# A decoder layer with gated attention, cross-attention and feed-forward block

A Trainium2 kernel in raw Bass, and a series of changes to it. Each change is traced through the code, then its result is given.

The kernel handles eight batch rows of 256 tokens as a software pipeline: one `step(p, a, b, c)` projects row `p`, computes the first attention for row `a` and the second for row `b`, and finishes row `c`. The sync queue issues the loads and stores, the Tensor engine multiplies into eight PSUM banks, the Scalar and Vector engines evacuate these, and they and the GpSimd engine scale and normalise. Many operands are split into an F32R upper part and an F32R lower part, and the lower part is often placed over the bytes of its source, as `Wv2[1]` is over `Wv` inside `W2`. The gate logits go through `forget(n)`, which alternates between banks 7 and 4, and a feed-forward loop over four tiles of 512 tokens comes last. Semaphores alone order the engines; each wait names a running count of increments.

## The inputs

The reference program's inputs, by name, type and shape:

~~~text
x: float32 [8, 256, 256]
ctx_1024: float32 [8, 256, 256]
L0_attn_Wq: float32 [256, 256]
L0_attn_Wk: float32 [256, 256]
L0_attn_Wv: float32 [256, 256]
L0_attn_Wf: float32 [256, 256]
L0_attn_g_norm_w: float32 [64]
L0_attn_Wo: float32 [256, 256]
L0_xattn_W_Q: float32 [16, 256, 16]
L0_xattn_W_K: float32 [16, 256, 16]
L0_xattn_W_V: float32 [16, 256, 16]
L0_xattn_g_w: float32 [256, 256]
L0_xattn_g_b: float32 [256]
L0_xattn_out_w: float32 [256, 256]
L0_xattn_out_b: float32 [256]
L0_ffn_w1: float32 [256, 1024]
L0_ffn_b1: float32 [1024]
L0_ffn_w2: float32 [1024, 256]
L0_ffn_b2: float32 [256]
~~~

## The kernel

This version passes the check below. Parts that the changes do not touch are left out, as marked.

~~~python
import numpy as np
import concourse.bass as bass
from concourse import mybir
from concourse.alu_op_type import AluOpType as ALU
F32, F32R = mybir.dt.float32, mybir.dt.float32r
ACT = mybir.ActivationFunctionType
AX = mybir.AxisListType
B, T, D = 8, 256, 256
P = 128
NC = T // P
KK = D // P
HA, MA = 4, 64
HB, EB = 16, 16
F = 1024
NF = F // P
TT = 512
NT = B * T // TT
EPS = 1e-5
BIG = 1e30
PACK = T * KK
def decoder_kernel(nc, x_tok, x_feat, c_feat, wq, wk, wv, wf, gcol, wo, rq, rk, rv, gw, gb, ow, ob,
                   w1, b1, w2, b2, ident, mask, decay_w, rope, parity, state_mask, out):
    place = {}
    def sb(name, shape):
        place[name] = (nc.sbuf_base + 31) // 32 * 32
        return nc.alloc_sbuf_tensor(name, shape, F32)
    def over(name, shape, dtype, at, start=0):
        return nc.alloc_sbuf_tensor_at(name, shape, dtype, offset=place[at] + 4 * start)
    def sem(name):
        return nc.alloc_semaphore(name)
    def halves(ap):
        return ap.rearrange("p (c d) -> p c d", c=NC)
    W2 = sb("W2", [P, NF, D])
    Wq, Wk, Wv, Wf = (W2[:, 2 * n:2 * n + 2, :] for n in range(4))
    def split_weight(name, at, start=0):
        return (nc.alloc_sbuf_tensor(name + "h", [P, KK, D], F32R), over(name + "l", [P, KK, D], F32R, at, start))
    Wo, Gcol = sb("Wo", [P, KK, D]), sb("Gcol", [P, 1])
    RQ, RK, RV, GW, OW = (sb(n, [P, KK, D]) for n in ("RQ", "RK", "RV", "GW", "OW"))
    Wq2, Wk2, Wv2 = (split_weight(w, "W2", n * PACK) for n, w in enumerate(("Wq", "Wk", "Wv")))
    Wo2, RQ2, RK2, RV2, GW2, OW2 = (split_weight(w, w) for w in ("Wo", "RQ", "RK", "RV", "GW", "OW"))
    GB, OB, B2 = sb("GB", [P, D]), sb("OB", [P, D]), sb("B2", [P, D])
# ... lines 42 to 54 left out
    def split_tile(name, at=None):
        lower = over(name + "l", [P, KK, T], F32R, at) if at else nc.alloc_sbuf_tensor(name + "l", [P, KK, T], F32R)
        return nc.alloc_sbuf_tensor(name + "h", [P, KK, T], F32R), lower
    xTp, thq, thk = sb("xTp", [P, KK, T]), sb("thq", [P, PACK]), sb("thk", [P, PACK])
    xTp2 = split_tile("xTp", "xTp")
    kTs, qTs, vs = sb("kTs", [P, PACK]), sb("qTs", [P, PACK]), sb("vs", [P, PACK])
    work_a = sb("work_a", [P, 12 * PACK])
# ... lines 62 to 67 left out
    PT = Sm
# ... lines 69 to 86 left out
    NR = 8
    RS = 3
    Sb = work_c[:, 7 * PACK:10 * PACK].rearrange("p (n x) -> p n x", n=RS)
    rsq = gz
    rvar, rr = sb("rvar", [P, NC * HB]), sb("rr", [P, NC * HB])
    rnm, rgT = sb("rnm", [P, PACK]), split_tile("rgT")
    rg = rnm
    yB, x2 = x1b, sb("x2", [P, NC, D])
    xT = [halves(qc), halves(qs)]
    az = kc, ks
    bnB, mvB, rsB = sb("bnB", [P, NC, 6]), sb("mvB", [P, NC, 2]), sb("rsB", [P, NC])
    W1 = sb("W1", [P, KK, F])
    W1h, W2h = over("W1h", [P, KK, F], F32R, "work_a"), over("W2h", [P, NF, D], F32R, "work_a", 4 * PACK)
    W1l, W2l = over("W1l", [P, KK, F], F32R, "W1"), over("W2l", [P, NF, D], F32R, "W2")
    x2Th, x2Tl = over("x2Th", [P, B, PACK], F32R, "work_b"), over("x2Tl", [P, B, PACK], F32R, "f_all")
    HR = 4
    hid = over("hid", [P, HR, TT], F32, "work_a", 8 * PACK)
    hidh, hidl = (over(name, [P, HR, TT], F32R, "work_c", n * HR * TT) for n, name in enumerate(("hidh", "hidl")))
    x2b = over("x2b", [P, 4, D], F32, "work_c", 8 * PACK)
    yF, xo = (over(name, [P, 4, D], F32, "work_b", (B + 2 * n) * PACK) for n, name in enumerate(("yF", "xo")))
    bnF, mvF, rsF = sb("bnF", [P, 4, 6]), sb("mvF", [P, 4, 2]), sb("rsF", [P, 4])
    bank = [nc.alloc_psum_tensor(f"bank{n}", [P, 512], F32) for n in range(8)]
    s_w_loop0, s_w_qkv, s_w_a, s_w_b, s_w_f = sem("w_loop0"), sem("w_qkv"), sem("w_a"), sem("w_b"), sem("w_f")
    s_xT = [sem("xT_even"), sem("xT_odd")]
    s_xTp = sem("xTp_in")
    s_xres, s_cT, s_out = sem("xres_in"), sem("cT_in"), sem("out_stored")
    s_half, s_wo, s_rvm, s_rv = sem("half"), sem("wo_scaled"), sem("rv_mean"), sem("rv_centred")
    s_pwh, s_pwl = sem("weights_upper"), sem("weights_lower")
    s_xph, s_xpl, s_cTh, s_cTl = sem("xTp_upper"), sem("xTp_lower"), sem("cT_upper"), sem("cT_lower")
    s_onTh, s_x1Th, s_rgTh = sem("onT_upper"), sem("x1T_upper"), sem("rgT_upper")
    s_Vp0 = sem("value_windows_cleared")
    s_qp, s_kp, s_vp, s_zp = sem("q_psum"), sem("k_psum"), sem("v_psum"), sem("z_psum")
    s_thq, s_thk, s_v, s_az, s_e = sem("q_tanh"), sem("k_tanh"), sem("v_kept"), sem("z_abs"), sem("z_exp")
    s_q, s_k, s_mz, s_ln, s_f = sem("q_kept"), sem("k_kept"), sem("z_min"), sem("z_ln"), sem("f_kept")
    s_ex, s_sg = sem("gate_exp"), sem("slot_gain")
    s_Ep, s_E01p, s_eq, s_ek, s_ex01 = sem("E_psum"), sem("E01_psum"), sem("e_query"), sem("e_key"), sem("e_next")
    s_kb, s_kb01 = sem("key_gain"), sem("key_gain_next")
    s_Sp, s_Sm = sem("S_psum"), sem("S_masked")
    s_kbTp, s_kbT = sem("kbT_psum"), sem("kbT")
    s_Lp, s_lg, s_mx, s_lc, s_pe = sem("L_psum"), sem("logits"), sem("logit_max"), sem("logits_shifted"), sem("p_exp")
    s_Z, s_zz, s_pa, s_paTp, s_paT = sem("p_sum"), sem("p_sum_sq"), sem("p_decayed"), sem("paT_psum"), sem("paT")
# ... lines 128 to 150 left out
    def logit_bank(n):
        return bank[(7, 4)[n % 2]]
    def heads(ap, h):
        return ap.rearrange("p (g e) -> p g e", g=NC * h)
    def per_head(stat, h, e):
        return stat.unsqueeze(2).to_broadcast([P, NC * h, e])
    def after(eng, semaphore, count):
        if not isinstance(count, int) or count > 0:
            eng.wait_ge(semaphore, count)
    def rows(count):
        return min(count, B) if isinstance(count, int) else count
    def quarters(ap, n):
        return ap.rearrange("p (h t) -> p h t", h=n)
# ... lines 164 to 166 left out
    def wide(b, c, hh):
        o = c * D + hh * MA
        return bank[b][:, o:o + P]
    def used(b):
        return bank[b].ap().rearrange("p (q m) -> p q m", q=4)[:, :, 0:MA]
    def packed(ap):
        return ap.rearrange("p (q m) -> p q m", q=4)
    def both_chunks(row_bias):
        return row_bias.unsqueeze(1).to_broadcast([P, NC, D])
    def swapped(ap):
        return ap.rearrange("p (n two) -> p n two", two=2)[:, :, ::-1]
    block = nc.Block()
    with block:
        @block.sync
        def _(sp):
            sp.dma_start(Wf, wf).then_inc(s_w_loop0, 16)
            def load_xT(n):
                if n >= 2:
                    sp.wait_ge(s_zp, n - 1)
                sp.dma_start(xT[n % 2][:], x_feat[n]).then_inc(s_xT[n % 2], 16)
            load_xT(0)
            load_xT(1)
            sp.dma_start(xTp[:], x_feat[0]).then_inc(s_xTp, 16)
            for w, src in ((Wv, wv), (Wq, wq), (Wk, wk)):
                sp.dma_start(w, src).then_inc(s_w_qkv, 16)
            load_xT(2)
            load_xT(3)
            for w, src in ((DecayW, decay_w), (Mask, mask), (Ident, ident), (Wo, wo), (Gcol, gcol)):
                sp.dma_start(w[:], src).then_inc(s_w_a, 16)
            sp.dma_start(xres[:], x_tok[0]).then_inc(s_xres, 16)
            sp.dma_start(cT[:], c_feat[0]).then_inc(s_cT, 16)
            sp.wait_ge(s_kp, 1)
            sp.dma_start(xTp[:], x_feat[1]).then_inc(s_xTp, 16)
            for w, src in ((RV, rv), (OW, ow), (RQ, rq), (RK, rk), (GW, gw), (GB, gb), (OB, ob),
                           (Rope, rope), (Parity, parity), (StateMask, state_mask)):
                sp.dma_start(w[:], src).then_inc(s_w_b, 16)
            for n in range(4, B):
                load_xT(n)
            for w, src in ((W1, w1), (B1, b1), (B2, b2)):
                sp.dma_start(w[:], src).then_inc(s_w_f, 16)
            def load_rows(i):
                sp.wait_ge(s_kp, i)
                sp.dma_start(xTp[:], x_feat[i]).then_inc(s_xTp, 16)
                sp.wait_ge(s_yA, i - 1)
                sp.dma_start(xres[:], x_tok[i - 1]).then_inc(s_xres, 16)
                sp.wait_ge(s_bvp, i - 1)
                sp.dma_start(cT[:], c_feat[i - 1]).then_inc(s_cT, 16)
            with sp.Fori(2, B) as i:
                load_rows(i)
            sp.wait_ge(s_yA, B - 1)
            sp.dma_start(xres[:], x_tok[B - 1]).then_inc(s_xres, 16)
            sp.wait_ge(s_bvp, B - 1)
            sp.dma_start(cT[:], c_feat[B - 1]).then_inc(s_cT, 16)
            sp.wait_ge(s_kp, B)
            sp.dma_start(W2[:], w2).then_inc(s_w_f, 16)
            with sp.Fori(0, NT) as n:
                sp.wait_ge(s_xo, 4 * n + 4)
                sp.dma_start(out[n], xo[:]).then_inc(s_out, 16)
            sp.wait_ge(s_out, 16 * NT)
        @block.tensor
        def _(pe):
            mm, tr = nc.tensor.matmul, nc.tensor.transpose
            def forget(n):
                pe.wait_ge(s_xT[n % 2], 16 * (n // 2 + 1))
                if n >= 2:
                    pe.wait_ge(s_mz, n - 1)
                    pe.wait_ge(s_az, n - 1)
                for c in range(NC):
                    for kk in range(KK):
                        last = mm(logit_bank(n)[:, c * D:(c + 1) * D], xT[n % 2][:, kk, c * P:(c + 1) * P], Wf[:, kk, :],
                                  start=kk == 0, stop=kk == KK - 1)
                last.then_inc(s_zp, 1)
            pe.wait_ge(s_w_loop0, 16)
            forget(0)
            forget(1)
            def three_passes(a, b):
                return [(u, w, kk) for kk in range(KK) for u, w in ((a[0], b[0]), (a[0], b[1]), (a[1], b[0]))]
            def p_v(i):
                pe.wait_ge(s_xpl, i + 1)
                after(pe, s_Sb, NR * (i - 2) + 6)
                project(bank[6], xTp2, Wv2, s_vp)
            def p_qk(i, b, w, done, n):
                after(pe, s_Sb, NR * (i - 2) + n)
                for g in range(KK):
                    for m, (w_part, x_part, kk) in enumerate(three_passes(w, xTp2)):
                        last = mm(bank[b][:, g * T:(g + 1) * T], w_part[:, kk, g * P:(g + 1) * P], x_part[:, kk, :],
                                  start=m == 0, stop=m == 3 * KK - 1)
                last.then_inc(done, 1)
            def a_decay(i):
                pe.wait_ge(s_f, i + 1)
                after(pe, s_on, 2 * i)
                mm(bank[0][:, 0:D], DecayW[:, 0, :], f_all[:, i, 0:D], start=True, stop=True)
                mm(bank[0][:, D:2 * D], DecayW[:, 0, :], f_all[:, i, D:2 * D], start=True, stop=True).then_inc(s_Ep, 1)
                mm(bank[1][:, 0:D], DecayW[:, 1, :], f_all[:, i, 0:D], start=True, stop=False)
                mm(bank[1][:, 0:D], DecayW[:, 2, :], f_all[:, i, D:2 * D], start=False, stop=True).then_inc(s_E01p, 1)
            def a_scores(i):
                pe.wait_ge(s_k, i + 1)
                pe.wait_ge(s_q, i + 1)
                after(pe, s_onT, i)
                after(pe, s_yA, i)
                for g in range(KK):
# ... lines 268 to 279 left out
                last.then_inc(s_Sp, 1)
            def transposes(dst, src, ready, count, done, chunk_major=True):
                pe.wait_ge(ready, count)
                for g in range(KK):
                    for c in range(NC):
                        o = (g * NC + c) * P
                        i = c * D + g * P if chunk_major else o
                        last = tr(dst[:, o:o + P], src[:, i:i + P], Ident[:])
                last.then_inc(done, 1)
            def a_kbT(i):
                pe.wait_ge(s_Sm, 4 * i + 4)
                transposes(bank[0], kb, s_kb, i + 1, s_kbTp)
# ... lines 292 to 302 left out
            def a_paT(i):
                after(pe, s_kxT, i)
                transposes(bank[1], pa, s_pa, i + 1, s_paTp, chunk_major=False)
            def a_weights(i):
# ... lines 307 to 313 left out
                last.then_inc(s_PTp, 1)
            def a_state(i):
                pe.wait_ge(s_kbT, i + 1)
                pe.wait_ge(s_v, i + 1)
                for g in range(KK):
                    last = mm(bank[0][:, g * P:(g + 1) * P], kb01[:, g * P:(g + 1) * P], vs[:, g * P:(g + 1) * P],
                              start=True, stop=True)
                last.then_inc(s_Hvp, 1)
# ... lines 322 to 333 left out
            def project(dst, srcT, w, done):
                for c in range(NC):
                    for m, (x_part, w_part, kk) in enumerate(three_passes(srcT, w)):
                        last = mm(dst[:, c * D:(c + 1) * D], x_part[:, kk, c * P:(c + 1) * P], w_part[:, kk, :],
                                  start=m == 0, stop=m == 3 * KK - 1)
                last.then_inc(done, 1)
            def a_onT(i):
                transposes(bank[2], on, s_on, 2 * i + 2, s_onTp, chunk_major=False)
            def a_project(i):
                pe.wait_ge(s_onT, i + 1)
                pe.wait_ge(s_pwl, 4)
                project(bank[3], onT, Wo2, s_Yp)
            def b_k(i):
                pe.wait_ge(s_cTl, i + 1)
                pe.wait_ge(s_v, rows(i + 2))
                project(bank[6], cT2, RK2, s_bkp)
            def b_x1T(i):
                pe.wait_ge(s_k, rows(i + 2))
                transposes(bank[5], x1.ap().rearrange("p c d -> p (c d)"), s_x1, NC * (i + 1), s_x1Tp)
            def b_qg(i):
                pe.wait_ge(s_x1T, i + 1)
                project(bank[5], x1T, RQ2, s_bqp)
                pe.wait_ge(s_kcs, i + 1)
                project(bank[6], x1T, GW2, s_bgp)
            def b_v(i):
                after(pe, s_rnm, i)
                project(bank[7], cT2, RV2, s_bvp)
            def b_kxT(i):
                transposes(bank[1], kx, s_kx, i + 1, s_kxTp)
            def b_qxT(i):
                transposes(bank[5], qx, s_qx, i + 1, s_qxTp)
            def b_state(i):
                pe.wait_ge(s_vb, i + 1)
                for g in range(KK):
                    last = mm(bank[7][:, g * P:(g + 1) * P], kx[:, g * P:(g + 1) * P], vb[:, g * P:(g + 1) * P],
                              start=True, stop=True)
                last.then_inc(s_Stp, 1)
# ... lines 371 to 383 left out
            def b_sum(i, n):
                c, j = n // 4, n % 4
                pe.wait_ge(s_Sb, NR * i + n + 1)
                if n == 0:
                    pe.wait_ge(s_St, i + 1)
                    for g in range(KK):
                        mm(bank[7][:, D + g * P:D + (g + 1) * P], qxT[:, g, :], St[:, g, :], start=g == 0, stop=False,
                           skip_group_check=True)
                for g in range(KK):
                    for par in range(2):
                        h = 2 * j + par
                        last = mm(bank[7][:, c * D + g * P:c * D + (g + 1) * P],
                                  Sb[:, n % RS, (2 * g + par) * P:(2 * g + par + 1) * P],
                                  Vp[:, c * KK + g, h * P:(h + 1) * P], start=False, stop=True, skip_group_check=True)
                last.then_inc(s_ret, 1)
            def b_rgT(i, b=4):
                pe.wait_ge(s_q, rows(i + 3))
                transposes(bank[b], rg, s_rg, i + 1, s_rgTp)
            def b_project(i, b=4):
                pe.wait_ge(s_rgT, i + 1)
                project(bank[b], rgT, OW2, s_Y2p)
            def b_x2T(i, b=0):
                pe.wait_ge(s_Hv, rows(i + 3))
                transposes(bank[b], x2.ap().rearrange("p c d -> p (c d)"), s_x2, NC * (i + 1), s_x2Tp)
            def step(p, a, b, c, gates=False):
# ... lines 409 to 414 left out
                    b_x1T(b)
                    b_k(b)
                if a is not None:
                    a_kbT(a)
                if gates:
                    forget(3)
                if a is not None:
                    a_logits(a)
                if gates:
                    forget(4)
                    forget(5)
                if b is not None:
                    b_kxT(b)
                if c is not None:
                    b_rgT(c)
                if b is not None:
                    b_qg(b)
                    b_v(b)
                if c is not None:
                    b_project(c)
                if b is not None:
                    b_qxT(b)
                if a is not None:
                    a_state(a)
                if b is not None:
                    b_state(b)
                if a is not None:
                    a_paT(a)
                if b is not None:
                    for n in range(RS):
                        b_scores(b, n)
                    b_sum(b, 0)
                    b_scores(b, 3)
                if c is not None:
                    b_x2T(c)
                if a is not None:
                    a_weights(a)
                if gates:
                    forget(6)
                if b is not None:
                    b_sum(b, 1)
                    b_scores(b, 4)
# ... lines 457 to 466 left out
                if gates:
                    forget(7)
                    pe.wait_ge(s_mz, B)
                    pe.wait_ge(s_az, B)
                if p is not None:
                    p_v(p)
                if a is not None:
                    a_onT(a)
                if b is not None:
                    b_sum(b, 6)
                if p is not None:
                    p_qk(p, 4, Wq2, s_qp, 7)
                if a is not None:
                    a_project(a)
                if b is not None:
                    b_sum(b, 7)
                if p is not None:
                    p_qk(p, 5, Wk2, s_kp, 8)
            pe.wait_ge(s_az, 2)
            pe.wait_ge(s_mz, 2)
            pe.wait_ge(s_pwl, 3)
            step(0, None, None, None)
            pe.wait_ge(s_w_a, 5 * 16)
            step(1, 0, None, None, gates=True)
            pe.wait_ge(s_pwl, 9)
            step(2, 1, 0, None)
            with pe.Fori(3, B) as i:
                step(i, i - 1, i - 2, i - 3)
            step(None, B - 1, B - 2, B - 3)
            step(None, None, B - 1, B - 2)
            xh, xl = (x.rearrange("p (n r) x -> p n r x", r=2) for x in (x2Th, x2Tl))
            def ffn_up(n, f):
                passes = [(w, x, kk) for kk in range(KK) for w, x in ((W1h, xh), (W1h, xl), (W1l, xh))]
                for m, (w, x, kk) in enumerate(passes):
                    last = mm(bank[f % HR].ap().rearrange("p (r t) -> p r t", r=2), w[:, kk, f * P:(f + 1) * P],
                              x[:, n, :, kk * T:(kk + 1) * T],
                              start=m == 0, stop=m == len(passes) - 1)
                last.then_inc(s_hp, 1)
            def ffn_down(n, f):
# ... lines 506 to 508 left out
                for t in range(4):
                    for m, (h, w) in enumerate(((hidh, W2h), (hidh, W2l), (hidl, W2h))):
                        last = mm(bank[4 + t // 2][:, (t % 2) * D:(t % 2 + 1) * D], h[:, f % HR, t * P:(t + 1) * P], w[:, f, :],
                                  start=f == 0 and t % 2 == 0 and m == 0, stop=f == NF - 1 and m == 2, skip_group_check=True)
                last.then_inc(s_hused, 1)
            def ffn(n, last_row=None):
# ... lines 515 to 517 left out
                for f in range(NF):
# ... lines 519 to 522 left out
                    ffn_down(n, f)
                    if last_row is not None and f == 2:
                        b_rgT(last_row, 6)
                    if last_row is not None and f == 4:
                        b_project(last_row, 6)
                    if last_row is not None and f == 7:
                        b_x2T(last_row, 7)
            pe.wait_ge(s_wl, 2)
            pe.wait_ge(s_x2T, B - 1)
            ffn(0, last_row=B - 1)
            with pe.Fori(1, NT) as n:
                ffn(n)
        @block.scalar
        def _(act):
            activation = nc.scalar.activation
            def split_upper(dst, src, done):
                activation(dst, src, ACT.Copy).then_inc(done, 1)
            def forget(n):
                act.wait_ge(s_zp, n + 1)
                if n >= 2:
                    act.wait_ge(s_e, n - 1)
                activation(az[n % 2], logit_bank(n)[:], ACT.Abs).then_inc(s_az, 1)
                act.wait_ge(s_az, n + 1)
                activation(e_all[:, n, :], az[n % 2], ACT.Exp, scale=-1.0).then_inc(s_e, 1)
            def forget_ln(n0, n1):
                act.wait_ge(s_e, n1)
                activation(e_all[:, n0:n1, :], e_all[:, n0:n1, :], ACT.Ln, bias=1.0).then_inc(s_ln, n1 - n0)
            forget(0)
            forget(1)
            forget_ln(0, 2)
            act.wait_ge(s_w_qkv, 3 * 16)
            for w2, w in ((Wv2, Wv), (Wq2, Wq), (Wk2, Wk)):
                split_upper(w2[0][:], w, s_pwh)
            act.wait_ge(s_xTp, 16)
            split_upper(xTp2[0][:], xTp[:], s_xph)
            def split_c(i):
                act.wait_ge(s_cT, 16 * (i + 1))
                split_upper(cT2[0][:], cT[:], s_cTh)
            def p_split(i):
                if isinstance(i, int) and i == 0:
                    return
                act.wait_ge(s_xTp, 16 * (i + 1))
                split_upper(xTp2[0][:], xTp[:], s_xph)
            def p_v(i):
                act.wait_ge(s_vp, i + 1)
                after(act, s_Op, i)
                activation(vs[:], bank[6][:], ACT.Copy).then_inc(s_v, 1)
            def p_tanh(i, b, ready, th, done, used_by):
                act.wait_ge(ready, i + 1)
                after(act, used_by, i)
                activation(th[:], bank[b][:], ACT.Tanh, scale=0.5).then_inc(done, 1)
            def a_gains(i):
                act.wait_ge(s_f, i + 1)
# ... lines 576 to 585 left out
            def a_kbT(i):
                act.wait_ge(s_kbTp, i + 1)
                after(act, s_PTp, i)
                activation(kbT.rearrange("p g c t -> p (g c t)"), bank[0][:], ACT.Copy).then_inc(s_kbT, 1)
            def a_exp(i):
                act.wait_ge(s_lc, i + 1)
                after(act, s_onTp, i)
                activation(pe_x[:], lg[:], ACT.Exp, scale=1.0 / 32.0).then_inc(s_pe, 1)
            def a_state(i):
                act.wait_ge(s_Hvp, i + 1)
                after(act, s_Op, i)
                for hh in range(2):
                    r = slice(64 * hh, 64 * hh + 64)
                    last = activation(Hv[r, :].rearrange("p (g m) -> p g m", g=KK)[:, :, 64 * hh:64 * hh + 64],
                                      bank[0][r, 0:D].rearrange("p (g m) -> p g m", g=KK)[:, :, 64 * hh:64 * hh + 64], ACT.Copy)
                last.then_inc(s_Hv, 1)
            def a_paT(i):
                act.wait_ge(s_paTp, i + 1)
                activation(paT.rearrange("p g c t -> p (g c t)"), bank[1][:], ACT.Copy).then_inc(s_paT, 1)
# ... lines 605 to 609 left out
            def a_onT(i):
                act.wait_ge(s_onTp, i + 1)
                after(act, s_Yp, i)
                split_upper(onT[0].ap().rearrange("p k t -> p (k t)"), bank[2][:], s_onTh)
            def b_x1T(i):
                act.wait_ge(s_x1Tp, i + 1)
                after(act, s_bgp, i)
                split_upper(x1T[0].ap().rearrange("p k t -> p (k t)"), bank[5][:], s_x1Th)
            def b_v(i):
                act.wait_ge(s_bvp, i + 1)
                after(act, s_ret, NR * i)
                activation(vb[:], bank[7][:, 0:D], ACT.Copy)
                activation(Vp.rearrange("p a (h w) -> p a h w", w=P + EB)[:, :, :, 0:EB],
                           bank[7].ap().rearrange("p (a h e) -> p a h e", a=NC * KK, e=EB), ACT.Copy).then_inc(s_vb, 1)
# ... lines 624 to 627 left out
            def b_kxT(i):
                act.wait_ge(s_kxTp, i + 1)
                activation(kxT.rearrange("p g c t -> p (g c t)"), bank[1][:], ACT.Copy).then_inc(s_kxT, 1)
            def b_qxT(i):
                act.wait_ge(s_qxTp, i + 1)
                qp = bank[5].ap().rearrange("p (g c t) -> p (g c) t", g=KK, c=NC)
                for par in range(2):
                    activation(qxP[:, :, :, par, :].rearrange("p g c t -> p (g c) t"), qp, ACT.Copy,
                               scale=Parity[:, par:par + 1])
                activation(qxT[:], bank[5].ap().rearrange("p (g c t) -> p g c t", g=KK, c=NC)[:, :, 1, :],
                           ACT.Copy).then_inc(s_qxP, 1)
# ... lines 639 to 642 left out
            def b_rgT(i, b=4):
                act.wait_ge(s_rgTp, i + 1)
                after(act, s_Y2p, i)
                split_upper(rgT[0].ap().rearrange("p k t -> p (k t)"), bank[b][:], s_rgTh)
            def b_x2T(i, b=0):
                act.wait_ge(s_x2Tp, i + 1)
                activation(x2T_all[:, i, :], bank[b][:], ACT.Copy).then_inc(s_x2T, 1)
            def split_weights():
                act.wait_ge(s_wo, 1)
                act.wait_ge(s_w_b, 10 * 16)
                act.wait_ge(s_rv, 1)
                for w2, w in ((Wo2, Wo), (RK2, RK), (RQ2, RQ), (GW2, GW), (RV2, RV), (OW2, OW)):
                    split_upper(w2[0][:], w[:], s_pwh)
            def split_ffn_weights():
                act.wait_ge(s_w_f, 4 * 16)
                act.wait_ge(s_Yp, B)
                split_upper(W1h[:], W1[:], s_wh)
                split_upper(W2h[:], W2[:], s_wh)
            def step(p, a, b, c, setup=False, ffn_weights=False):
                if a is not None:
                    a_gains(a)
                if setup:
                    forget(2)
                if b is not None:
                    b_x1T(b)
                if a is not None:
                    a_kbT(a)
                if setup:
                    forget(3)
                if b is not None:
                    b_kxT(b)
                if c is not None:
                    b_rgT(c)
                if a is not None:
                    a_exp(a)
                if setup:
                    forget(4)
                    forget(5)
                if b is not None:
                    b_v(b)
                    b_gate(b)
                    b_qxT(b)
                if a is not None:
                    a_state(a)
                    a_paT(a)
                if setup:
                    forget(6)
                    split_weights()
                if ffn_weights:
                    split_ffn_weights()
                if c is not None:
                    b_x2T(c)
                if p is not None:
                    p_split(p)
                if a is not None:
                    split_c(a)
                    a_square(a)
                if setup:
                    forget(7)
                    forget_ln(2, B)
                if p is not None:
                    p_v(p)
                if a is not None:
                    a_onT(a)
                if p is not None:
                    p_tanh(p, 4, s_qp, thq, s_thq, s_q)
                if b is not None:
                    b_square(b)
                if p is not None:
                    p_tanh(p, 5, s_kp, thk, s_thk, s_k)
# ... lines 713 to 721 left out
            def split_x2(n):
                for r in range(2):
                    act.wait_ge(s_x2T, 2 * n + r + 1)
                    split_upper(x2Th[:, 2 * n + r, :], x2T_all[:, 2 * n + r, :], s_xh)
            def ffn(n, last_row=None):
                for f in range(NF):
                    if last_row is not None and f == 6:
                        b_rgT(last_row, 6)
                    if f == 5 and not (isinstance(n, int) and n == NT - 1):
                        split_x2(n + 1)
                    act.wait_ge(s_hp, NF * n + f + 1)
# ... lines 733 to 747 left out
        def _(dve):
            v = nc.vector
            def split_lower(dst, src, upper, ready, count, done):
                dve.wait_ge(ready, count)
                v.tensor_tensor(dst, src, upper.bitcast(F32), ALU.subtract).then_inc(done, 1)
            def split_bank(parts, b, ready, i, done):
                split_lower(parts[1].ap().rearrange("p k t -> p (k t)"), bank[b][:],
                            parts[0].ap().rearrange("p k t -> p (k t)"), ready, i + 1, done)
            def forget(n):
                dve.wait_ge(s_az, n + 1)
                v.tensor_scalar(f_all[:, n, :], logit_bank(n)[:], 0.0, None, ALU.min).then_inc(s_mz, 1)
            def p_swish(i, b, th, ready, dst, done):
                dve.wait_ge(ready, i + 1)
                after(dve, s_Sp, 2 * i)
                v.scalar_tensor_tensor(dst[:], th[:], 1.0, bank[b][:], ALU.add, ALU.mult).then_inc(done, 1)
            for tile, value in ((Hv, 0.0), (Half, -0.5), (One, 1.0), (Eps, EPS), (EpsA, MA * EPS), (EpsB, EB * EPS)):
                dve.memset(tile[:], value).then_inc(s_half, 1)
            forget(0)
            forget(1)
            dve.wait_ge(s_mz, 2)
            dve.wait_ge(s_ln, 2)
            v.tensor_tensor(f_all[:, 0:2, :], f_all[:, 0:2, :], e_all[:, 0:2, :], ALU.subtract).then_inc(s_f, 2)
            for n, (w2, w) in enumerate(((Wv2, Wv), (Wq2, Wq), (Wk2, Wk))):
                split_lower(w2[1][:], w, w2[0][:], s_pwh, n + 1, s_pwl)
            def layer_norm_stats(i, y, bn, mv, s_y, s_bn, s_mv, tiles, counts=1):
                dve.wait_ge(s_y, counts * (i + 1))
                for c in range(tiles):
                    v.bn_stats(bn[:, c, :], y[:, c, :]).then_inc(s_bn, 1)
                for c in range(tiles):
                    dve.wait_ge(s_bn, tiles * i + c + 1)
                    dve.nop(nofuse=True)
                    v.bn_aggr(mv[:, c, :], bn[:, c, :]).then_inc(s_mv, 1)
            def layer_norm_apply(i, y, mv, rs, s_rs, tiles, dst, s_dst):
                dve.wait_ge(s_rs, i + 1)
                for c in range(tiles):
                    v.tensor_scalar(dst[:, c, :], y[:, c, :], mv[:, c, 0:1], rs[:, c:c + 1], ALU.subtract, ALU.mult)\
                        .then_inc(s_dst, 1)
            def a_keys(i):
                dve.wait_ge(s_ex, i + 1)
                v.tensor_scalar(ex[:], ex[:], -1.0, 1.0, ALU.mult, ALU.add).then_inc(s_sg, 1)
                dve.wait_ge(s_ek, i + 1)
                dve.wait_ge(s_sg, i + 1)
# ... lines 790 to 794 left out
            def a_mask(i):
                after(dve, s_Op, i)
                for n, b in enumerate((2, 3)):
                    dve.wait_ge(s_Sp, 2 * i + 1)
                    v.tensor_tensor(quarters(Sm[:, n, :], 2), quarters(bank[b][:], 2), mask_two, ALU.mult).then_inc(s_Sm, 1)
# ... lines 800 to 839 left out
            def a_x1(i):
                after(dve, s_x1b, i)
                layer_norm_apply(i, yA, mvA, rsA, s_rsA, NC, x1, s_x1)
            def b_rope(i, src, s_ready, c_out, s_out, kind, s_done, *s_used):
                dve.wait_ge(s_ready, i + 1)
                for s in s_used:
                    after(dve, s, i)
                v.tensor_tensor(c_out, bank[src][:], Rope[:, 2 * kind].rearrange("p c d -> p (c d)"), ALU.mult)
                v.tensor_tensor(s_out.rearrange("p (n two) -> p n two", two=2), swapped(bank[src][:]),
                                Rope[:, 2 * kind + 1].rearrange("p c (n two) -> p (c n) two", two=2), ALU.mult)\
                    .then_inc(s_done, 1)
            def b_gate(i):
                dve.wait_ge(s_bgp, i + 1)
                v.tensor_tensor(halves(gz[:]), halves(bank[6][:]), both_chunks(GB[:]), ALU.add).then_inc(s_gz, 1)
            def b_gate2(i):
                dve.wait_ge(s_gt, i + 1)
                v.scalar_tensor_tensor(gate[:], gt[:], 1.0, gz[:], ALU.add, ALU.mult).then_inc(s_gate, 1)
            def b_state(i):
                dve.wait_ge(s_Stp, i + 1)
                v.tensor_tensor(St.ap().rearrange("p g d -> p (g d)"), bank[7][:, 0:D],
                                StateMask.ap().rearrange("p g d -> p (g d)"), ALU.mult).then_inc(s_St, 1)
# ... lines 861 to 885 left out
            def scale_weights():
                dve.wait_ge(s_w_a, 5 * 16)
                v.tensor_scalar(Wo[:], Wo[:], Gcol[:, 0:1], MA ** 0.5, ALU.mult, ALU.mult).then_inc(s_wo, 1)
                dve.wait_ge(s_w_b, 10 * 16)
                v.tensor_scalar(OW[:], OW[:], 0.5 * EB ** 0.5, None, ALU.mult)
                rv_heads = RV.ap().rearrange("p k (h e) -> p (k h) e", e=EB)
# ... lines 892 to 897 left out
            def split_weights():
                for n, (w2, w) in enumerate(((Wo2, Wo), (RK2, RK), (RQ2, RQ), (GW2, GW), (RV2, RV), (OW2, OW))):
                    split_lower(w2[1][:], w[:], w2[0][:], s_pwh, n + 4, s_pwl)
            def step(p, a, b, c, setup=False):
                if a is not None:
# ... lines 903 to 974 left out
            def split_x2(n):
                for r in range(2):
                    split_lower(x2Tl[:, 2 * n + r, :], x2T_all[:, 2 * n + r, :], x2Th[:, 2 * n + r, :],
                                s_xh, 2 * n + r + 1, s_xl)
            def ffn(n, last_row=None):
                first, last = (isinstance(n, int) and n == m for m in (0, NT - 1))
                for f in range(NF):
                    if f == 2 and not first:
                        layer_norm_stats(n - 1, yF, bnF, mvF, s_yF, s_bnF, s_mvF, 4, counts=4)
                    if f == 4 and not first:
                        layer_norm_apply(n - 1, yF, mvF, rsF, s_rsF, 4, xo, s_xo)
                    if f == 2 and last_row is not None:
                        b_gated(last_row)
                    if f == 6 and last_row is not None:
                        split_bank(rgT, 6, s_rgTh, last_row, s_rgT)
                    if f == 6 and not last:
                        split_x2(n + 1)
                    after(dve, s_hused, NF * n + f + 1 - HR)
                    split_lower(hidl[:, f % HR, :], hid[:, f % HR, :], hidh[:, f % HR, :], s_hh, NF * n + f + 1, s_hl)
                if last_row is not None:
                    b_residual(last_row, 6)
# ... lines 996 to 1011 left out
        def _(pool):
            g = nc.gpsimd
            def rstd(dst, var, eps, n, s_mid, s_done, i):
                g.tensor_tensor(dst, var, eps[:].to_broadcast([P, n]), ALU.add).then_inc(s_mid, 1)
                pool.wait_ge(s_mid, i + 1)
                g.tensor_tensor(dst, dst, Half[:, 0:n], ALU.pow).then_inc(s_done, 1)
            def split_lower(dst, src, upper, ready, count, done):
                pool.wait_ge(ready, count)
                g.tensor_tensor(dst[:], src[:], upper[:].bitcast(F32), ALU.subtract).then_inc(done, 1)
            def a_decayed(i):
                pool.wait_ge(s_Z, i + 1)
                g.tensor_tensor(zz[:], Zs[:], Zs[:], ALU.mult).then_inc(s_zz, 1)
# ... lines 1024 to 1040 left out
            def b_rope_k(i):
                pool.wait_ge(s_kcs, i + 1)
                g.tensor_tensor(kx[:], kc[:], ks[:], ALU.add).then_inc(s_kx, 1)
            def b_rope_q(i):
                pool.wait_ge(s_qcs, i + 1)
                g.tensor_tensor(qx[:], qc[:], qs[:], ALU.add).then_inc(s_qx, 1)
# ... lines 1047 to 1056 left out
            def step(p, a, b, c, ffn_weights=False):
                if b is not None:
                    b_rope_k(b)
                    b_rope_q(b)
                if c is not None:
                    b_rstd(c)
                if b is not None:
                    b_bias(b)
                if p is not None:
                    split_lower(xTp2[1], xTp, xTp2[0], s_xph, p + 1, s_xpl)
                if a is not None:
                    split_lower(cT2[1], cT, cT2[0], s_cTh, a + 1, s_cTl)
                    a_decayed(a)
                    a_norm(a)
                    a_rstd(a)
                if ffn_weights:
                    split_lower(W1l, W1, W1h, s_wh, 1, s_wl)
                    split_lower(W2l, W2, W2h, s_wh, 2, s_wl)
                if b is not None:
                    b_norm(b)
# ... lines 1077 to 1079 left out
            step(1, 0, None, None)
            pool.wait_ge(s_mz, B)
            pool.wait_ge(s_ln, B)
            g.tensor_tensor(f_all[:, 2:B, :], f_all[:, 2:B, :], e_all[:, 2:B, :], ALU.subtract).then_inc(s_f, B - 2)
            pool.wait_ge(s_w_b, 10 * 16)
            step(2, 1, 0, None)
            with pool.Fori(3, B) as i:
# ... lines 1087 to 1095 left out
            def ffn_rstd(n):
                pool.wait_ge(s_mvF, 4 * (n + 1))
                rstd(rsF[:], mvF[:, :, 1], Eps, 4, s_vf, s_rsF, n)
# ... lines 1099 to 1105 left out
def shape_constants():
# ... lines 1107 to 1109 left out
    mid = P // 2 - 1
    src, tok = s[:, None], s[None, :]
    own = ((src > mid) & (src <= tok)).astype(np.float32) - ((src <= mid) & (src > tok)).astype(np.float32)
    later = (src > tok).astype(np.float32)
    nxt = (src <= mid).astype(np.float32) * np.ones((P, P), np.float32)
    decay_w = np.stack([own, later, nxt], axis=1) / np.float32(8.0)
    f32 = np.float32
# ... lines 1117 to 1139 left out
def kernel(x, ctx_1024, L0_attn_Wq, L0_attn_Wk, L0_attn_Wv, L0_attn_Wf, L0_attn_g_norm_w, L0_attn_Wo,
# ... lines 1141 to 1144 left out
    def tokens(a):
        return a.reshape(B, NC, P, D).transpose(0, 2, 1, 3)
    def features(a):
        return a.transpose(0, 2, 1).reshape(B, KK, P, T).transpose(0, 2, 1, 3)
    def weight(w):
        return w.reshape(w.shape[0] // P, P, w.shape[1]).transpose(1, 0, 2)
    def head_weight(w):
        return weight(w.transpose(1, 0, 2).reshape(D, D))
    def row(b):
        return np.broadcast_to(b[None, :], (P, D))
    arrays = dict(
        x_tok=tokens(x), x_feat=features(x), c_feat=features(ctx_1024),
        wq=weight(L0_attn_Wq), wk=weight(L0_attn_Wk), wv=weight(L0_attn_Wv), wf=weight(L0_attn_Wf),
        gcol=np.concatenate([L0_attn_g_norm_w] * 2)[:, None], wo=weight(L0_attn_Wo),
        rq=head_weight(L0_xattn_W_Q), rk=head_weight(L0_xattn_W_K), rv=head_weight(L0_xattn_W_V),
# ... lines 1160 to 1165 left out
    for name, a in arrays.items():
        a = np.ascontiguousarray(a)
        feed[f"in_{name}"] = a
        ins[name] = nc.dram_tensor(f"in_{name}", a.shape, mybir.dt.from_np(a.dtype), kind="ExternalInput").ap()
    out = nc.dram_tensor("out_rows", (NT, P, 4, D), F32, kind="ExternalOutput").ap()
# ... lines 1171 to 1175 left out
~~~

## The check

Each version is built for the chip and then run in the instruction-level simulator with its race detector on. The run must end, and the outputs must be finite and agree with the reference within bounds. A version can fail by a data race (a PSUM bank conflict among them), a semaphore race, a deadlock, NaN or inf, wrong values, a read of memory that it has not written, or a refusal by the build. The simulator fills memory that was never written with NaN and refuses most reads of bytes that still belong to an earlier tile.

## Change 1, to the kernel above

This one passes the check and is taken as given; a later change starts from it.

~~~diff
--- before.py
+++ after.py
@@ -246,6 +246,10 @@
                 after(pe, s_Sb, NR * (i - 2) + 6)
                 project(bank[6], xTp2, Wv2, s_vp)
             def p_qk(i, b, w, done, n):
+                if isinstance(i, int) and i == 0:
+                    pe.wait_ge(s_az, 2)
+                    pe.wait_ge(s_mz, 2)
+                    pe.wait_ge(s_pwl, 3)
                 after(pe, s_Sb, NR * (i - 2) + n)
                 for g in range(KK):
                     for m, (w_part, x_part, kk) in enumerate(three_passes(w, xTp2)):
~~~

## Change 2, to the kernel above

~~~diff
--- before.py
+++ after.py
@@ -763,6 +763,7 @@
             for tile, value in ((Hv, 0.0), (Half, -0.5), (One, 1.0), (Eps, EPS), (EpsA, MA * EPS), (EpsB, EB * EPS)):
                 dve.memset(tile[:], value).then_inc(s_half, 1)
             forget(0)
+            split_lower(Wv2[1][:], Wv, Wv2[0][:], s_pwh, 1, s_pwl)
             forget(1)
             dve.wait_ge(s_mz, 2)
             dve.wait_ge(s_ln, 2)
~~~

The change adds on the Vector engine, between `forget(0)` and `forget(1)`, a `split_lower` of `Wv` into `Wv2[1]`, and keeps the later loop over `Wv2`, `Wq2` and `Wk2`. Two things are to be checked: whether each count of `s_pwl` awaited by the Tensor engine still stands for the lower parts it needs, and whether `Wv` holds the original weights at every `split_lower` that reads it.

The Tensor engine awaits `s_pwl` 3 before `step(0, None, None, None)`. The Vector engine's increments are now `Wv`, `Wv` again, `Wq`, `Wk`, so 3 no longer covers the lower part of `Wk`, which `p_qk(0, 5, Wk2, s_kp, 8)` reads. Counts 4 and 9 are one short in the same way: 4 stands for `Wk`, not `Wo`, and 9 stops at `RV`. That is a fault, but another is met while `s_pwl` is still 1.

`split_weight(w, "W2", n * PACK)` places the lower part of `Wv` at float 1024 of `W2`. `Wv` is `W2[:, 4:6, :]`, floats 1024 to 1535, the same bytes. The added `split_lower` reads `Wv` and writes `Wv2[1]` over it. The kept loop starts with `(Wv2, Wv)` and reads `Wv` from `W2` again, where the bytes now belong to the lower tensor. No load refills them between the two calls, so the read of `W2` is refused. A chip would subtract the upper part a second time and leave wrong value weights.

Verdict: it reads memory that it has not written, or goes out of bounds.

Result: the version read memory that it had not written, or went out of bounds.

~~~text
RuntimeError: Attempt to read data for sbuf tensor W2 (id: 6) accessed memory that's potentially conflicting with
  - Wvl_51 (line 28, 
~~~

## Change 3, on top of change 1

~~~diff
--- before.py
+++ after.py
@@ -486,9 +486,7 @@
                     b_sum(b, 7)
                 if p is not None:
                     p_qk(p, 5, Wk2, s_kp, 8)
-            pe.wait_ge(s_az, 2)
-            pe.wait_ge(s_mz, 2)
-            pe.wait_ge(s_pwl, 3)
+            pe.wait_ge(s_pwl, 1)
             step(0, None, None, None)
             pe.wait_ge(s_w_a, 5 * 16)
             step(1, 0, None, None, gates=True)
@@ -767,12 +765,13 @@
             for tile, value in ((Hv, 0.0), (Half, -0.5), (One, 1.0), (Eps, EPS), (EpsA, MA * EPS), (EpsB, EB * EPS)):
                 dve.memset(tile[:], value).then_inc(s_half, 1)
             forget(0)
+            split_lower(Wv2[1][:], Wv, Wv2[0][:], s_pwh, 1, s_pwl)
             forget(1)
             dve.wait_ge(s_mz, 2)
             dve.wait_ge(s_ln, 2)
             v.tensor_tensor(f_all[:, 0:2, :], f_all[:, 0:2, :], e_all[:, 0:2, :], ALU.subtract).then_inc(s_f, 2)
-            for n, (w2, w) in enumerate(((Wv2, Wv), (Wq2, Wq), (Wk2, Wk))):
-                split_lower(w2[1][:], w, w2[0][:], s_pwh, n + 1, s_pwl)
+            for n, (w2, w) in enumerate(((Wq2, Wq), (Wk2, Wk))):
+                split_lower(w2[1][:], w, w2[0][:], s_pwh, n + 2, s_pwl)
             def layer_norm_stats(i, y, bn, mv, s_y, s_bn, s_mv, tiles, counts=1):
                 dve.wait_ge(s_y, counts * (i + 1))
                 for c in range(tiles):
~~~

The change moves the Vector engine's split of `Wv` ahead of `forget(1)` and shortens the Tensor engine's waits before `step(0, None, None, None)` to one count of `s_pwl`. Two things are to be checked: whether `p_v(0)` touches only operands and a bank that are ready at that count, and whether the `s_pwh` counts awaited by the Vector engine match the order of the Scalar engine's upper splits.

`p_v(0)` waits for `s_xpl` 1; its `after(pe, s_Sb, NR * (i - 2) + 6)` has count -10, for which `after` issues nothing. It reads both parts of `xTp2` and `Wv2` and writes `bank[6]`. `s_xpl` is raised by a GpSimd split that waits for the upper part at `s_xph`, and `s_pwl` 1 by the Vector split of `Wv`, which waits for `s_pwh` 1. `logit_bank` gives banks 7 and 4 to `forget(0)` and `forget(1)`, so bank 6 is clear of them. Bank 4 is written by `p_qk(0, 4, Wq2, s_qp, 7)`, which first waits for `s_az` 2, `s_mz` 2 and `s_pwl` 3.

The Scalar loop splits `Wv`, `Wq`, `Wk`, giving `s_pwh` 1, 2, 3. The Vector engine waits for 1, then `n + 2`, which is 2 and 3, in the same order. The lower part of `Wv` covers floats 1024 to 1535 of `W2`, leaving `Wq` and `Wk` whole. Holding back Vector `forget(1)` closes no circle of waits: the Scalar engine reaches the `Wv` split through `s_zp` 2, and the Tensor engine's `forget(1)` skips its `s_mz` wait because `n` is below 2.

Verdict: it passes the check.

Result: the version passed the check.

## Change 4, on top of change 3

~~~diff
--- before.py
+++ after.py
@@ -106,7 +106,7 @@
     yF, xo = (over(name, [P, 4, D], F32, "work_b", (B + 2 * n) * PACK) for n, name in enumerate(("yF", "xo")))
     bnF, mvF, rsF = sb("bnF", [P, 4, 6]), sb("mvF", [P, 4, 2]), sb("rsF", [P, 4])
     bank = [nc.alloc_psum_tensor(f"bank{n}", [P, 512], F32) for n in range(8)]
-    s_w_loop0, s_w_qkv, s_w_a, s_w_b, s_w_f = sem("w_loop0"), sem("w_qkv"), sem("w_a"), sem("w_b"), sem("w_f")
+    s_w_loop0, s_w_v, s_w_qk, s_w_a, s_w_b, s_w_f = sem("w_loop0"), sem("w_v"), sem("w_qk"), sem("w_a"), sem("w_b"), sem("w_f")
     s_xT = [sem("xT_even"), sem("xT_odd")]
     s_xTp = sem("xTp_in")
     s_xres, s_cT, s_out = sem("xres_in"), sem("cT_in"), sem("out_stored")
@@ -187,8 +187,9 @@
             load_xT(0)
             load_xT(1)
             sp.dma_start(xTp[:], x_feat[0]).then_inc(s_xTp, 16)
-            for w, src in ((Wv, wv), (Wq, wq), (Wk, wk)):
-                sp.dma_start(w, src).then_inc(s_w_qkv, 16)
+            sp.dma_start(Wv, wv).then_inc(s_w_v, 16)
+            for w, src in ((Wq, wq), (Wk, wk)):
+                sp.dma_start(w, src).then_inc(s_w_qk, 16)
             load_xT(2)
             load_xT(3)
             for w, src in ((DecayW, decay_w), (Mask, mask), (Ident, ident), (Wo, wo), (Gcol, gcol)):
@@ -550,13 +551,15 @@
                 act.wait_ge(s_e, n1)
                 activation(e_all[:, n0:n1, :], e_all[:, n0:n1, :], ACT.Ln, bias=1.0).then_inc(s_ln, n1 - n0)
             forget(0)
+            act.wait_ge(s_xTp, 16)
+            split_upper(xTp2[0][:], xTp[:], s_xph)
+            act.wait_ge(s_w_v, 16)
+            split_upper(Wv2[0][:], Wv, s_pwh)
             forget(1)
             forget_ln(0, 2)
-            act.wait_ge(s_w_qkv, 3 * 16)
-            for w2, w in ((Wv2, Wv), (Wq2, Wq), (Wk2, Wk)):
+            act.wait_ge(s_w_qk, 2 * 16)
+            for w2, w in ((Wq2, Wq), (Wk2, Wk)):
                 split_upper(w2[0][:], w, s_pwh)
-            act.wait_ge(s_xTp, 16)
-            split_upper(xTp2[0][:], xTp[:], s_xph)
             def split_c(i):
                 act.wait_ge(s_cT, 16 * (i + 1))
                 split_upper(cT2[0][:], cT[:], s_cTh)
~~~

The change replaces `s_w_qkv` with `s_w_v` for `Wv` and `s_w_qk` for `Wq` and `Wk`, and moves the Scalar engine's first splits of `xTp` and `Wv` before `forget(1)`. Two things are to be checked: whether each new wait covers exactly the loads its split reads, and whether the Scalar, Vector and Tensor engines can all pass their start-up waits in the new order.

`s_w_v` receives 16 from one load, that of `Wv`, and `act.wait_ge(s_w_v, 16)` asks for all of it. `s_w_qk` receives 32 from `Wq` and `Wk`, and the wait for `2 * 16` is their full sum, ahead of both splits. `act.wait_ge(s_xTp, 16)` is met by the load of `x_feat[0]` alone: the next load on that semaphore follows `sp.wait_ge(s_kp, 1)`, and the key projection of row 0 needs `s_xpl` 1, which follows this very split through `s_xph`.

At start-up the sync queue issues `Wf`, two `xT` tiles, `xTp` and the three weights before its first wait. The Tensor engine's `forget(0)` and `forget(1)` wait only for loads, so `s_zp` reaches 2. The Scalar engine passes `s_zp` 1, the two loads, then `s_zp` 2, needing nothing from Vector. Its splits raise `s_pwh` as `Wv` 1, `Wq` 2, `Wk` 3, the order the Vector engine awaits between its two `forget` calls and after them. `s_pwl` 1 releases `step(0, None, None, None)`, and 3 releases `p_qk(0, ...)`.

Verdict: it passes the check.

Result: the version passed the check.
